# A change to a kernel

A Trainium2 kernel in Tile. Each change is traced through the code before it is run; then its result is given, and at the end why.

## The inputs

From the reference program:

~~~python
kernel_name = 'mk_gnn_preln_d1_gnn_r8_06bf6d'
_drawn_inputs = setup_inputs
def setup_inputs(seed: int=0):
    np.random.seed(seed)
    _w = jnp.asarray
    def _rec_inputs():
        import jax
        import jax.numpy as jnp
        _gk = jax.random.key(seed)
        x = -0.0003713 + 1 * jax.random.normal(jax.random.fold_in(_gk, 1), (12500, 256), jnp.float32)
        _s = jax.random.randint(jax.random.fold_in(_gk, 2), (100000,), 0, 12500, jnp.int32)
        _d = jax.random.randint(jax.random.fold_in(_gk, 3), (100000,), 0, 12500, jnp.int32)
        _loop = jnp.arange(12500, dtype=jnp.int32)
        src = jnp.concatenate([_s, _d, _loop])
        dst = jnp.concatenate([_d, _s, _loop])
        _o = jnp.argsort(dst, stable=True)
        src = src[_o]
        dst = dst[_o]
        edge_type_8 = jax.random.randint(jax.random.fold_in(_gk, 12), (212500,), 0, 8, jnp.int32)
        return (x, src, dst, edge_type_8)
    x, src, dst, edge_type_8 = _rec_inputs()
    def _L0_gnn_setup():
        import jax, jax.numpy as jnp
        import numpy as np
        N_NODES = 6250
        N_EDGES = 100000
        IN_FEAT = 256
        OUT_FEAT = 256
        NUM_RELS = 8
        ALPHA = 0.5
        key = jax.random.key(seed)
        k1, k2, k3, k4, k5, k6 = jax.random.split(key, 6)
        x = jax.random.normal(k1, (N_NODES, IN_FEAT), dtype=jnp.float32)
        edge_index = jax.random.randint(k2, (2, N_EDGES), 0, N_NODES, dtype=jnp.int64)
        edge_type = jax.random.randint(k3, (N_EDGES,), 0, NUM_RELS, dtype=jnp.int64)
        gain = float(np.sqrt(2.0))
        lim_w = gain * float(np.sqrt(6.0 / (IN_FEAT + OUT_FEAT)))
        weight = jax.random.uniform(k4, (NUM_RELS, IN_FEAT, OUT_FEAT), dtype=jnp.float32, minval=-lim_w, maxval=lim_w)
        loop_weight = jax.random.uniform(k5, (IN_FEAT, OUT_FEAT), dtype=jnp.float32, minval=-lim_w, maxval=lim_w)
        h_bias = jnp.zeros((OUT_FEAT,), dtype=jnp.float32)
        return {'edge_index': edge_index, 'x': x, 'edge_type': edge_type, 'weight': weight, 'h_bias': h_bias, 'loop_weight': loop_weight}
    _L0_gnn_all = _L0_gnn_setup()
    _L0_gnn_in = {k: v for k, v in _L0_gnn_all.items() if k in ('weight', 'h_bias', 'loop_weight')}
    del _L0_gnn_all
    return {'x': x, 'src': src, 'dst': dst, 'edge_type_8': edge_type_8, 'L0_gnn_weight': _L0_gnn_in['weight'], 'L0_gnn_h_bias': _L0_gnn_in['h_bias'], 'L0_gnn_loop_weight': _L0_gnn_in['loop_weight']}
def setup_inputs(seed=0):
    import zlib
    import numpy as np
    out = dict(_drawn_inputs(seed))
    spreads = {'L0_gnn_h_bias': (0.0, 0.31)}
    factors = {}
    for name, (base, spread) in spreads.items():
        noise = np.random.default_rng([zlib.crc32(name.encode()), seed]).standard_normal(out[name].shape)
        drawn = base * np.exp(spread * noise) if base else spread * noise
        out[name] = jnp.asarray(drawn.astype(out[name].dtype))
    for name, factor in factors.items():
        out[name] = (out[name] * factor).astype(out[name].dtype)
    return out
~~~

## The kernel

This version passes the check below. Parts that the changes do not touch are left out, as marked.

~~~python
import dataclasses
from contextlib import ExitStack
import concourse.bass as bass
import concourse.tile as tile
from concourse import mybir
from concourse.masks import make_identity, make_lower_triangular
from concourse._compat import with_exitstack
F32 = mybir.dt.float32
BF16 = mybir.dt.bfloat16
U8 = mybir.dt.uint8
I32 = mybir.dt.int32
AF = mybir.ActivationFunctionType
ALU = mybir.AluOpType
AX = mybir.AxisListType
PSUM = bass.MemoryType.PSUM
DRAM = bass.MemoryType.DRAM
SYNC_DEP = mybir.DependencyInfo(mybir.DependencyClass.Sync, mybir.DependencyReason.DATA)
DVE = mybir.EngineType.DVE
SP = mybir.EngineType.SP
ACT = mybir.EngineType.Activation
P = 128
EPS = 1e-5
ALPHA = 0.5
XG = 4
EDGES = 271
TURN = 16
RAW = 112
SPAN = TURN * EDGES
BEFORE = 6
WIDE = 312
SHIFT = 6
LASTS = 22
PLACES = 32
TURNS = 256
NEAR = 8
WIN = 22
REACH = ((0, 13), (0, 22))
GROUP = 128
SLOTS = 6
CLEARED = 3
RING = GROUP * SLOTS
MSGS = 66
AHEAD = 64
STARTED = 24
STEEP = 2
NARROW = 170
SLOPE = 5
NEXT = 24
CLOSE = 8
SINGLE = 28
FETCH = 4
SOURCES = 32
BY_SP = (0, 2)
HOLD = 8
FAR = 36
COUNTERS = 4
QUAD = 4
LEAD = 4
PAIR = 2
LAG = 1
BANKS = 4
DELAY = 6
# ... lines 63 to 68 stand in the diff
PREP = 232
LOADED = 20
EARLY = 44
SETTLE = 4
ROOM = 5
SHARE = 1.15
OVERDUE = 24
REGS = 16
class Plan:
    def __init__(self, N, E):
        U = PAIR * P
        first = RAW * U
        self.NU = NU = -(-E // U) if E <= first else RAW + -(-(E - first) // EDGES)
        self.EU = E - (NU - 1) * U if E <= first else E - first - (NU - RAW - 1) * EDGES
        self.NB = NB = 1 + -(-max(0, NU - RAW) // P)
        self.NT = NU * PAIR - (1 if self.EU <= P else 0)
        self.rate = N / E * EDGES
        s = 6.5 * (E / 4) ** 0.5 + EDGES
        lines = [(U, 0), (EDGES, first - RAW * EDGES)]
        last = (1.05 * EDGES, 1.05 * (first - RAW * EDGES) - 0.05 * E - 0.8 * EDGES + s)
        self.low = [(a * N / E, (b - s) * N / E) for a, b in [*lines, last]]
        self.high = [(a * N / E, (b + s) * N / E) for a, b in lines]
        self.starts = list(range(0, N, GROUP))
        self.ends = self.starts[1:] + [N]
        self.NG = len(self.starts)
        self.last = [
            min([NU - 1, *(int((e + 2 - b) / a) + 1 for a, b in self.low)]) for e in self.ends]
        self.last[-1] = NU - 1
        self.first = [
            max(0, min(int((s - WIN - 2 - b) / a) for a, b in self.high) - 1) if s else 0
            for s in self.starts]
        self.blocks = [
            [k for k in range(1, NB)
             if max(a * (RAW + P * (k - 1)) + b for a, b in self.low) <= e + NEAR
             and max(a * min(NU - 1, RAW + P * k - 1) + b for a, b in self.high) + WIN + LASTS + 2 >= s]
            for s, e in zip(self.starts[::XG], self.starts[XG::XG] + [N])]
        self.typed = min([q for q, b in enumerate(self.blocks) if b], default=len(self.blocks))
        assert XG * self.typed >= SLOTS
def general_path(tc, x, src, dst, etype, bias, out, h32, w, wl, ident):
    nc = tc.nc
    N, D = x.shape
    E = src.shape[0]
    KC = D // P
    R = w.shape[2] // D
    with tc.tile_pool(name="gd", bufs=1, space=DRAM) as gd, \
            tc.tile_pool(name="gc", bufs=1) as gc, \
            tc.tile_pool(name="gs", bufs=1) as gs, \
            tc.tile_pool(name="gp", bufs=1, space=PSUM) as gp:
        hx = gd.tile([N * R, D], F32, name="hx")
        acc = gd.tile([N + P, D], F32, name="gacc")
        before = gc.tile([P, P], F32, name="before")
        make_lower_triangular(nc, before, val=1.0, diag=False)
        spare = gc.tile([P, 1], F32, name="spare")
        nc.gpsimd.iota(spare, pattern=[[0, 1]], base=N, channel_multiplier=1,
                       allow_small_or_imprecise_dtypes=True)
        bias_bc = gc.tile([P, D], F32, name="bias_bc")
        nc.sync.dma_start(
            bias_bc, bass.AP(tensor=bias.tensor, offset=bias.offset, ap=[[0, P], [1, D]]))
        def at(a, start, n):
            return a[start : start + n] if isinstance(start, int) else a[bass.ds(start, n)]
        def nodes(d0, n):
            hr = gs.tile([P, D], F32, name="g_hr")
            nc.sync.dma_start(hr[:n], at(h32, d0, n))
            xr = gs.tile([P, D], F32, name="g_xr")
# ... lines 133 to 138 left out
            ph = gp.tile([P, D], F32, name="g_ph")
# ... lines 140 to 144 left out
            hs = gs.tile([P, R, D], F32, name="g_hs")
            for r in range(R):
                pr = gp.tile([P, D], F32, name="g_pr")
                for c in range(KC):
                    nc.tensor.matmul(
                        pr[:n], ht[:, c, :n], w[:, c, r * D : (r + 1) * D],
# ... lines 151 to 154 left out
        def edges(e0, n):
# ... lines 156 to 162 left out
            row = gs.tile([P, P], I32, name="g_row")
            nc.sync.dma_start(row[:n, :n], at(dst, e0, n).unsqueeze(0).to_broadcast([n, n]))
            same = gs.tile([P, P], F32, name="g_same")
            nc.vector.tensor_copy(same[:n, :n], row[:n, :n])
# ... lines 167 to 178 left out
                of[:n], c["s"][:n], float(R), c["t"][:n], op0=ALU.mult, op1=ALU.add)
            m = gs.tile([P, D], F32, name="g_m")
            nc.gpsimd.indirect_dma_start(
                out=m[:n], out_offset=None, in_=hx[:, :],
                in_offset=bass.IndirectOffsetOnAxis(ap=of[:n, 0:1], axis=0))
            ps = gp.tile([P, D], F32, name="g_ps")
            nc.tensor.matmul(ps[:n], same[:n, :n], m[:n], start=True, stop=True)
            ss = gs.tile([P, D], F32, name="g_ss")
            nc.vector.tensor_copy(ss[:n], ps[:n])
            nc.gpsimd.indirect_dma_start(
                out=acc[:, :], out_offset=bass.IndirectOffsetOnAxis(ap=to[:n, 0:1], axis=0),
                in_=ss[:n], in_offset=None, compute_op=ALU.add)
        for body, total in ((nodes, N), (edges, E)):
            if total // P:
                with tc.For_i(0, total // P * P, P) as i:
                    body(i, P)
            if total % P:
                body(total // P * P, total % P)
        nc.sync.dma_start(out, acc[:N])
@with_exitstack
def kernel_body(
    ctx: ExitStack,
    tc: tile.TileContext,
    x: bass.AP,
    src: bass.AP,
    dst: bass.AP,
    etype: bass.AP,
    weight: bass.AP,
    bias: bass.AP,
    loop_weight: bass.AP,
    out: bass.AP,
):
    nc = tc.nc
    N, D = x.shape
    E = src.shape[0]
    R = weight.shape[0]
    KC = D // P
    C = R * max(n for _, n in REACH)
    assert KC * R * WIN <= 512
    plan = Plan(N, E)
    NT = plan.NT
    U = PAIR * P
    NU = plan.NU
    EU = plan.EU
    NB = plan.NB
    TB, SB = (R - 1).bit_length(), SHIFT
    assert R == 1 << TB and N << (TB + SB) < 1 << 24
    assert RAW <= P and RAW % REGS == 0 and WIDE - U < 1 << SB and SPAN < N and P % TURN == 0 and BEFORE + EDGES < WIDE
    scale = ALPHA**0.5
    loop_scale = (1.0 - ALPHA) ** 0.5
    dram = ctx.enter_context(tc.tile_pool(name="dram", bufs=1, space=DRAM))
    h32 = dram.tile([N, D], F32, name="h32")
    h32_bytes = h32.bitcast(U8).rearrange("n d -> (n d)").unsqueeze(0)
    const = ctx.enter_context(tc.tile_pool(name="const", bufs=1))
    ident = const.tile([P, P], F32, name="ident")
    eps = const.tile([P, 1], F32, name="eps")
    ones = const.tile([P, 1], F32, name="ones")
    w = const.tile([P, KC, R * D], F32, name="w")
    wl = const.tile([P, KC, D], F32, name="wl")
    low = const.tile([P, NB], F32, name="low")
    high = const.tile([P, NB], F32, name="high")
    counts = const.tile([P, NB], F32, name="counts")
# ... lines 241 to 246 stand in the diff
    flag = const.tile([1, 1], I32, name="flag")
    NK = -(-N // RING)
    wraps = const.tile([P, NK], F32, name="wraps")
    def row_of(u):
        return (0, u) if u < RAW else (1 + (u - RAW) // P, (u - RAW) % P)
    def place_of(t):
        u, i = divmod(t, PAIR)
        half = 0 if PAIR * u + 1 == NT else PAIR - 1 - i
        b, row = row_of(u)
        return b, half, row
    with ExitStack() as main:
        ring = main.enter_context(tc.tile_pool(name="ringp", bufs=1))
        acc = ring.tile([P, KC, R, RING + 2 * WIN], F32, name="acc")
        ep = main.enter_context(tc.tile_pool(name="ep", bufs=1))
        rowp = main.enter_context(tc.tile_pool(name="rowp", bufs=ROWS))
        idx = main.enter_context(tc.tile_pool(name="idx", bufs=2))
        cols = main.enter_context(tc.tile_pool(name="cols", bufs=2))
        small = main.enter_context(tc.tile_pool(name="small", bufs=4))
        msgs = main.enter_context(tc.tile_pool(name="msgs", bufs=MSGS // PAIR))
        ohs = main.enter_context(tc.tile_pool(name="ohs", bufs=2 + LEAD // QUAD))
        early = main.enter_context(tc.tile_pool(name="early", bufs=1))
        marks = main.enter_context(tc.tile_pool(name="marks", bufs=1))
        selves = main.enter_context(tc.tile_pool(name="selves", bufs=SLOTS + 1))
        types = main.enter_context(tc.tile_pool(name="types", bufs=2))
        ps_e = main.enter_context(tc.tile_pool(name="ps_e", bufs=1, space=PSUM))
        banks = [ps_e.tile([P, 512], F32, name=f"ps{i}") for i in range(BANKS)]
        ps_c = main.enter_context(tc.tile_pool(name="ps_c", bufs=1, space=PSUM))
        fixed = ps_c.tile([P, 512], F32, name="fixed")
        iota_f = fixed[:, :C]
        packed = fixed[:, C : C + WIDE].bitcast(I32)
        assert C + WIDE <= 512
        ps_d = main.enter_context(tc.tile_pool(name="ps_d", bufs=1, space=PSUM))
        pt = ps_d.tile([P, 512], F32, name="pt")
        ps_o = main.enter_context(tc.tile_pool(name="ps_o", bufs=1, space=PSUM))
        outs = [ps_o.tile([P, 2, D], F32, name=f"po{i}") for i in range(2)]
        msg, oh, offsets, kind = {}, {}, {}, {}
        firsts, stops, loops, marked, typed, gidx, col = {}, {}, {}, {}, {}, {}, {}
        added, zeroed = {}, {}
        single, fetches = {}, {SP: [], ACT: []}
        counters = [tc.alloc_semaphore(f"rows{i}") for i in range(COUNTERS)]
        fetched, summed = {}, {}
        state = {"h32": None}
        runs = {}
        def in_run(kind, i, last):
            name, count = runs.get(kind, (None, 0))
            key = f"{kind}{count}"
            if last:
                if name is not None:
                    tc.declare_fence(i.ins, group=key)
                runs[kind] = (None, count + 1)
            else:
                tc.no_tile_sem_insts.add(i.ins.name)
                tc.add_to_no_dep_group(key, i.ins)
                runs[kind] = (key, count)
            return i
        def load_indices(b):
            nat = {name: ep.tile([P, WIDE + 1], I32, name=f"nat_{name}") for name in "std"}
            if b == 0:
                for name, a in (("s", src), ("d", dst), ("t", etype)):
                    nc.sync.dma_start(nat[name][:, :U], bass.AP(
                        tensor=a.tensor, offset=a.offset, ap=[[U, P], [1, U]]))
                return nat
            rows_ = min(P, NU - RAW - (b - 1) * P)
            first = RAW * U + (b - 1) * P * EDGES
            begins = [first + r * EDGES - BEFORE for r in range(rows_)]
            full = sum(e + WIDE + 1 <= E for e in begins)
            spans = [first + k * SPAN for k in range(-(-rows_ // TURN))]
            nat["spans"] = small.tile([P, 2], I32, name="spans")
# ... lines 315 to 319 left out
            for name, a, more in (("s", src, 0), ("d", dst, 1), ("t", etype, 0)):
# ... lines 321 to 324 left out
                for r in range(full, rows_):
# ... lines 326 to 330 left out
            for k, e in enumerate(spans):
                n = min(TURN, rows_ - k * TURN)
# ... lines 333 to 336 left out
        def turned(got, cols, to):
            def turn():
                for i in range(PAIR):
                    half = slice(i * P, (i + 1) * P)
                    in_run("turns", nc.tensor.transpose(
# ... lines 342 to 350 left out
        def kept_sources(b, got):
            def keep():
                single[b] = idx.tile([P, P], I32, name="single")
                nc.vector.tensor_single_scalar(
                    single[b], got["sf"][:, :P], float(D * 4), op=ALU.mult)
# ... lines 356 to 364 left out
        def sources(b, got):
            if b == 0:
                def copy():
                    nc.vector.tensor_copy(work_tile(got, "sf", 2)[:, :U], got["s"][:, :U])
                return [copy, *turned(
# ... lines 370 to 373 left out
            def spans():
                got["from_"] = small.tile([P, 1], F32, name="from_")
                nc.vector.tensor_tensor(got["from_"], got["spans"][:, 0:1], steps, op=ALU.add)
                got["kept"] = small.tile([P, 1], F32, name="kept")
# ... lines 378 to 382 left out
            def stays():
                nc.vector.tensor_scalar(
                    work_tile(got, "stay", 1), got["rise"], 0.0, None, op0=ALU.is_equal)
                firsts[b] = small.tile([P, 1], F32, name="firsts")
# ... lines 387 to 411 left out
        def last_edges(b, got):
# ... lines 413 to 434 left out
            def number():
                got["ends"] = small.tile([P, 1], F32, name="number")
                nc.vector.tensor_reduce(got["ends"], got["end"][:, :EDGES], AX.X, ALU.add)
                stops[b] = small.tile([P, 1], F32, name="ends")
                nc.vector.tensor_tensor(stops[b], firsts[b], got["ends"], op=ALU.add)
            def kept():
# ... lines 441 to 443 left out
                loops[b] = small.tile([P, 2, PLACES + LASTS], BF16, name="loops")
# ... lines 445 to 448 left out
            def begins():
                at = small.tile([P, LASTS], I32, name="at")
# ... lines 451 to 457 left out
        def columns(b, got):
            halves = [(slice(i * P, (i + 1) * P), o, n)
                      for i, (o, n) in enumerate(REACH if b < NB - 1 else ((0, WIN), (0, WIN)))]
            def bases():
                if b == 0:
                    got["first"] = got["d"][:, 0:1]
                else:
                    up = small.tile([P, 1], I32, name="up")
                    nc.vector.tensor_single_scalar(
                        up, got["rest"][:, 0:1], TB, op=ALU.logical_shift_right)
                    got["first"] = small.tile([P, 1], F32, name="first")
                    nc.vector.tensor_tensor(got["first"], up, got["from_"], op=ALU.add)
                got["base"] = small.tile([P, 1], F32, name="base")
                nc.vector.tensor_scalar(
                    got["base"], got["first"], low[:, b : b + 1], high[:, b : b + 1],
# ... lines 473 to 500 left out
            def offs():
                off = small.tile([P, 1], F32, name="off")
                nc.vector.tensor_tensor(off, got["from_"], got["base"], op=ALU.subtract)
                got["add"] = small.tile([P, PAIR], F32, name="add")
                for i, (_, o, _) in enumerate(halves):
# ... lines 506 to 508 left out
            def fits():
                fit = got["fit"] = small.tile([P, 1], F32, name="fit")
# ... lines 511 to 513 left out
                far = small.tile([P, 4], F32, name="far")
                nc.vector.tensor_tensor(far[:, 0:1], got["first"], got["base"], op=ALU.subtract)
# ... lines 516 to 528 left out
            def moved():
                work_tile(got, "col", 2)
                for i, (h, _, _) in enumerate(halves):
# ... lines 532 to 545 left out
            def sum_():
                got["valid"] = small.tile([P, 1], F32, name="valid")
# ... lines 548 to 559 left out
        def places(b, got):
            def wraps_():
                got["wrapped"] = small.tile([P, NK], F32, name="wrapped")
                nc.vector.tensor_scalar(
                    got["wrapped"], wraps, got["base"][:, 0:1], None, op0=ALU.is_lt)
            def turns():
                got["turns"] = small.tile([P, 1], F32, name="turns")
                nc.vector.tensor_reduce(got["turns"], got["wrapped"], AX.X, ALU.add)
            def position():
                got["pos"] = small.tile([P, 1], F32, name="pos")
# ... lines 570 to 574 left out
            def keep():
                place[b] = small.tile([1, P], I32, name="offs")
                nc.vector.tensor_copy(place[b], pt[0:1, :P])
            return [wraps_, turns, position, lambda: shared(turn, [(2, keep)], wait=SETTLE)]
        def verdict(got):
            def count():
                got["count"] = small.tile([P, 1], F32, name="count")
                nc.vector.tensor_reduce(got["count"], counts, AX.X, ALU.add)
            def total():
                nc.tensor.matmul(pt[0:1, 0:1], got["count"], ones, start=True, stop=True)
            def differs():
                nc.vector.tensor_scalar(flag, pt[0:1, 0:1], float(E), None, op0=ALU.not_equal)
            def compare():
                shared(total, [(2, differs)], wait=SETTLE)
            return [count, compare]
        place = {}
        jobs, active, writes, background = [], [], [], []
        done = {"norm": 0, "weights": False, "late": [], "tile": None, "free": 0, "step": False}
        def shared(first, then, ready=lambda: True, wait=0):
            if done["tile"] is None:
                first()
                for _, f in then:
                    f()
                return
            jobs.append((first, list(then), ready, done["tile"] + wait, done["step"]))
        def advance(t):
            if active:
                at, f, _ = active[0]
                if t is None and writes:
                    writes.pop(0)[2]()
                elif (t is None or at <= t) and not writes:
                    active.pop(0)
                    f()
                    if not active:
                        done["free"] = done["tile"] + ROOM
                return
            for k, (first, then, ready, at, of_step) in enumerate(jobs):
                if ready() and (t is None or max(at, done["free"]) <= t):
                    jobs.pop(k)
                    first()
                    active.extend((done["tile"] + d, f, of_step) for d, f in then)
                    return
        def step():
            while held():
                advance(None)
            done["step"] = True
            background.pop(0)[1]()
            done["step"] = False
        def held():
            return any(j[-1] for j in active) or any(j[-1] for j in jobs)
        def prepare(b):
            got = {}
            return [
                lambda: got.update(load_indices(b)), *sources(b, got), *last_edges(b, got),
                *columns(b, got), *places(b, got), *(verdict(got) if b == NB - 1 else [])]
        pieces = []
        for d in range(0, N, XG * P):
            k = min(XG, (N - d) // P)
            pieces += [(d, k, P)] if k else []
            if (N - d) // P < XG and (N - d) % P:
                pieces.append((d + k * P, 1, N - d - k * P))
        def rows_of(a, i):
# ... lines 637 to 653 stand in the diff
            stats, parts = bunch[0], bunch[1:]
            bunch.clear()
            rows_ = [(row, n) for r, n, _ in parts for row in r]
            k = len(rows_)
            halves = stats[:, :k, :].rearrange("p k (h c) -> p k h c", h=2)
            both = small.tile([P, 2 * BATCH, 3], F32, name="both")
            nc.vector.tensor_tensor(both[:, :k, :], halves[:, :, 0, :], halves[:, :, 1, :], op=ALU.add)
            spread = small.tile([P, 2 * BATCH], F32, name="spread")
            nc.vector.tensor_tensor(
                spread[:, :k], halves[:, :, 0, 1], halves[:, :, 1, 1], op=ALU.subtract)
            nc.vector.scalar_tensor_tensor(
                spread[:, :k], spread[:, :k], D / 4.0, spread[:, :k], op0=ALU.mult, op1=ALU.mult)
            nc.vector.tensor_tensor(spread[:, :k], spread[:, :k], both[:, :k, 2], op=ALU.add)
            rstd = small.tile([P, 2 * BATCH], F32, name="rstd")
            nc.scalar.activation(rstd[:, :k], spread[:, :k], AF.Sqrt, bias=eps, scale=1.0 / D)
            shift = small.tile([P, 2 * BATCH], F32, name="shift")
            def after():
                nc.vector.reciprocal(rstd[:, :k], rstd[:, :k])
                nc.vector.scalar_tensor_tensor(
                    shift[:, :k], both[:, :k, 1], -0.5, rstd[:, :k], op0=ALU.mult, op1=ALU.mult)
                for j, (row, n) in enumerate(rows_):
                    nc.scalar.activation(
                        row, row, AF.Relu, bias=shift[:n, j : j + 1], scale=rstd[:n, j : j + 1])
                for _, _, then in parts:
                    if then is not None:
                        then()
            return [after]
        xts = {}
        def load_rows(i):
            if i < len(pieces):
                _, k, n = pieces[i]
                xts[i] = rowp.tile([P, XG, D], F32, tag="rows", name="xt")
                nc.sync.dma_start(xts[i][:n, :k, :], rows_of(x, i))
        def norm_rows(i):
            d, k, n = pieces[i]
            xt = xts.pop(i)
            def rest():
                nc.sync.dma_start(rows_of(h32, i), xt[:n, :k, :])
                load_rows(i + ROWS - 2)
            moments([xt[:n, j, :] for j in range(k)], n, rest)
        def room(t):
            both = msgs.tile([P, PAIR, D], F32, name="msg")
            for i in range(PAIR):
                msg[t + i] = both[:, i, :]
        def single_rows(t):
            return (t % SINGLE == SINGLE - 1 and t + 2 * NEAR < NT
                    and state["h32"] is not None and t // QUAD * QUAD >= state["h32"] + LATE)
        def begin_fetch(t):
            if t not in msg:
                room(t - t % PAIR)
            fetched[t] = len(fetched)
            for k, r in enumerate(range(0, P, SOURCES)):
                engine = SP if k in BY_SP else ACT
                fetches[engine].append((
                    done["tile"] + HOLD,
                    lambda r=r, engine=engine: load_sources(t, r, engine)))
        def gather(t):
            if t % PAIR == 0 and t not in msg:
                room(t)
            if t % QUAD:
                kind[t] = kind[t - 1]
            else:
                kind[t] = "h" if state["h32"] is not None and t >= state["h32"] + LATE else "x"
            table = {"h": h32, "x": x}[kind[t]]
            b, i, u = place_of(t)
            if single_rows(t) and t not in fetched and t - done["tile"] >= FAR:
# ... lines 720 to 723 left out
            i = nc.gpsimd.indirect_dma_start(
                out=msg[t], out_offset=None, in_=table[:, :],
# ... lines 726 to 733 left out
        def load_sources(t, r0, engine):
            b, _, u = place_of(t)
            _, vals = nc.values_load_multi_w_load_instructions(
                single[b][u : u + 1, r0 : r0 + SOURCES], engines=[engine],
                min_val=0, max_val=(N - 1) * D * 4,
# ... lines 739 to 741 left out
            def fetch_row(i, v):
                j = queue.dma_start(
                    msg[t][r0 + i : r0 + i + 1, :].bitcast(U8), h32_bytes[:, bass.ds(v, D * 4)])
# ... lines 745 to 747 left out
                if i == 0 and k >= COUNTERS:
                    tc.add_manual_dep(
                        j.ins, summed[k - COUNTERS], SYNC_DEP, reason="counter is at rest")
            for i, v in reversed(list(enumerate(vals))):
                fetches[engine].insert(0, (0, lambda i=i, v=v: fetch_row(i, v)))
        def fetch(n):
            for list_ in fetches.values():
                for _ in range(n):
                    if list_ and list_[0][0] <= done["tile"]:
                        list_.pop(0)[1]()
# ... lines 758 to 773 left out
        def load_offsets(u0):
            n = min(REGS, NU - u0)
            b, q = row_of(u0)
            _, vals = nc.values_load_multi_w_load_instructions(
                place[b][0:1, q : q + n], engines=[DVE], min_val=0, max_val=RING - 1,
                skip_runtime_bounds_check_because="clamped to the ring where it is computed")
            for i, v in enumerate(vals):
                offsets[u0 + i] = v
        def edge_sums(t):
            m, o = msg.pop(t), oh.pop(t)
# ... lines 784 to 790 left out
            free = added.get(t // PAIR - BANKS)
            if i == 0 and free is not None and latest["pe"] is not None:
                tc.add_manual_dep(latest["pe"], free.name, SYNC_DEP, reason="bank is free")
            if i == 0 and latest["pe"] is not None:
# ... lines 795 to 799 left out
            for c in range(KC):
# ... lines 801 to 803 left out
                in_run("sums", j, end and c == KC - 1)
# ... lines 805 to 813 left out
        def add_sums(u, ps):
            empty = []
            for g in range(1, plan.NG):
                if plan.first[g] == u:
                    while plan.first[g] and (g, "slot") not in zeroed:
                        advance(None)
                    empty += [zeroed.pop(k) for k in [k for k in zeroed if k[0] == g]]
            a = acc[:, :, :, bass.ds(offsets.pop(u), WIN)]
# ... lines 822 to 832 left out
        def turn_nodes(g, pool):
            n = plan.ends[g] - plan.starts[g]
            pst = pt[:, : KC * P].rearrange("p (c d) -> p c d", c=KC)
            def turn():
                rows_ = got["h", g // XG][:, g % XG, :]
                for c in range(KC):
                    in_run("turns", nc.tensor.transpose(
                        pst[:, c, :n], rows_[:n, c * P : (c + 1) * P], ident[:n, :n]), c == KC - 1)
# ... lines 841 to 844 left out
        def begin(g):
# ... lines 846 to 849 left out
            def own(r):
# ... lines 851 to 854 left out
                in_run("own", i, r == R - 1)
                if r == R - 1:
                    zeroed[g, "slot"] = i.ins
            def write():
                for r in range(R):
                    writes.append((g, 0.42, lambda r=r: own(r)))
            shared(turn, [(2, write), (2, keep)], lambda: q in typed)
        def mark(q):
# ... lines 863 to 865 left out
            for k, b in enumerate(plan.blocks[q]):
                m = marks.tile([P, 2, XG * GROUP], BF16, tag=f"mark{k}", name="mark")
                for i, edge in enumerate((firsts[b], stops[b])):
                    in_run("marks", nc.vector.tensor_scalar(
                        m[:, i, :], line, edge, float(-plan.starts[XG * q]),
                        op0=ALU.subtract, op1=ALU.is_ge), b == plan.blocks[q][-1] and i == 1)
                marked[q].append((b, m))
        def find_types(q):
            def find():
                parts = [(b, m, i) for b, m in marked.pop(q) for i in range(2)]
                for b, m, i in parts:
                    in_run("types", nc.tensor.matmul(
# ... lines 878 to 891 left out
            def spread():
                nc.tensor.matmul(pt, ones_b[:LASTS], marked.pop(q), start=True, stop=True)
# ... lines 894 to 898 left out
        def load_groups(name, table, q):
# ... lines 900 to 903 left out
            rows_ = got[name, q] = rowp.tile([P, XG, D], F32, tag="rows", name=f"{name}r")
            if full:
                nc.sync.dma_start(
                    rows_[:, :full, :],
                    table[d0 : d0 + full * P].rearrange("(k p) d -> p k d", p=P))
            if rest:
                nc.sync.dma_start(rows_[:rest, full, :], table[d0 + full * P : d1])
        def group_ahead(g):
# ... lines 912 to 917 left out
            if g == 0:
                work.append((0.0, lambda: load(0)))
            if q < plan.typed:
# ... lines 921 to 923 left out
                work.append((0.4, turned_nodes))
            if k == XG - 2:
                work.append((0.0, lambda: load(q + 1)))
# ... lines 927 to 932 left out
        def group_work(g):
# ... lines 934 to 936 left out
            def product(r, c):
# ... lines 938 to 943 left out
                else:
                    lhs, rhs = acc[:, c, r, s0 : s0 + n], w[:, c, r * D : (r + 1) * D]
                i = nc.tensor.matmul(got["out", g][:n], lhs, rhs, start=(r == R and c == 0),
                                     stop=(r == R - 1 and c == KC - 1))
                latest["pe"] = in_run(
                    "loops" if r == R else "products", i, r >= R - 1 and c == KC - 1).ins
                if (r, c) == (R, 0) and g < 2:
                    tc.add_manual_dep(i.ins, done["bias"], SYNC_DEP, reason="one engine at a time")
# ... lines 952 to 954 left out
            def finish():
                q, k = divmod(g, XG)
                rows_ = got["x", q]
                nc.vector.tensor_add(rows_[:n, k, :], rows_[:n, k, :], outs[g % 2][:n, 1, :])
                nc.vector.tensor_add(rows_[:n, k, :], rows_[:n, k, :], got["out", g][:n])
                if XG * (q + 1) >= plan.NG:
                    nc.sync.dma_start(out[d0 : d0 + n], rows_[:n, k, :])
                elif k == XG - 1:
                    first = plan.starts[XG * q]
                    nc.sync.dma_start(
                        out[first : d0 + n].rearrange("(k p) d -> p k d", p=P), rows_)
# ... lines 966 to 979 left out
            def last():
                done["late"].append((done["tile"] + REST, finish))
            work = []
            for r in [R, *range(R)]:
                for c in range(KC):
                    work.append((0.55, lambda r=r, c=c: product(r, c)))
            work.append((0.0, last))
            return work
        with tc.manual_schedule():
# ... lines 989 to 995 left out
            tid = small.tile([P, NB], I32, name="tid")
# ... lines 997 to 1001 left out
            nc.vector.memset(ones, 1.0)
            nc.vector.memset(ones_b, 1.0)
            nc.vector.memset(zero, 0.0)
            head = len(sources(0, {}))
            for f in load[1 : 1 + head]:
                f()
            for t in range(min(STARTED, NT)):
                gather(t)
            gathered = min(STARTED, NT)
            for bound, lines in ((low, plan.low), (high, plan.high)):
                whole = small.tile([P, NB], I32, name="whole")
                f = small.tile([P, NB], F32, name="bound_f")
                nc.vector.tensor_scalar(f, tid, *lines[0], op0=ALU.mult, op1=ALU.add)
                for a, b in lines[1:]:
                    other = small.tile([P, NB], F32, name="bound_o")
                    nc.vector.tensor_scalar(other, tid, a, b, op0=ALU.mult, op1=ALU.add)
                    nc.vector.tensor_max(f, f, other)
                nc.vector.tensor_scalar(
                    whole, f, 0.0, float(max(0, N - WIN)), op0=ALU.max, op1=ALU.min)
                nc.vector.tensor_copy(bound, whole)
            turn = small.tile([P, 1], I32, name="turn")
            nc.vector.tensor_single_scalar(turn, tid[:, 0:1], TURN - 1, op=ALU.bitwise_and)
            for column, a, b in ((steps, EDGES - U, -BEFORE), (most, -U, SPAN)):
                nc.vector.tensor_scalar(
                    column, turn, float(a), float(b), op0=ALU.mult, op1=ALU.add)
            nc.vector.tensor_scalar(
                limit, tid[:, 0:1], float(row_of(NU - 1)[1]), float(-P if NT % PAIR else 0),
                op0=ALU.is_equal, op1=ALU.mult)
            nc.vector.tensor_scalar(limit, limit, float(U), None, op0=ALU.add)
            nc.vector.tensor_copy(line, iota_i)
            nc.vector.tensor_copy(iota_f, line[:, 1 : C + 1])
            for f in load[1 + head :]:
                f()
            nc.vector.memset(acc[:, :, :, RING:].rearrange("p c r d -> p (c r) d"), 0.0)
            for g in range(min(CLEARED, plan.NG)):
                clear(g)
            background += [(4 * (g - CLEARED), lambda g=g: clear(g))
                           for g in range(CLEARED, min(SLOTS, plan.NG))]
            def load_weights():
                bias_in = got["bias"] = rowp.tile([P, XG, D], F32, tag="rows", name="biasr")[:, 0, :]
                nc.sync.dma_start(
                    bias_in, bass.AP(tensor=bias.tensor, offset=bias.offset, ap=[[0, P], [1, D]]))
                for c in range(KC):
                    nc.sync.dma_start(
                        w[:, c, :].rearrange("p (r o) -> p r o", r=R),
                        weight[:, c * P : (c + 1) * P, :].rearrange("r p o -> p r o"))
                    nc.sync.dma_start(wl[:, c, :], loop_weight[c * P : (c + 1) * P, :])
            def scale_weights():
                for o in outs:
                    i = nc.vector.tensor_copy(o[:, 1, :], got["bias"])
                done["bias"] = i.ins.name
                for c in range(KC):
                    nc.scalar.mul(w[:, c, :], w[:, c, :], scale)
                    nc.scalar.mul(wl[:, c, :], wl[:, c, :], loop_scale)
                done["weights"] = True
            def norms_end(t):
                state["h32"] = t + AHEAD
                load_weights()
                background.append((t + 6, scale_weights))
                background.sort(key=lambda a: a[0])
            def blocks_ahead(t):
                for b in range(1, NB):
                    if t == max(0, PAIR * (RAW + P * (b - 1)) - PREP):
# ... lines 1065 to 1076 stand in the diff
            late = done["late"]
            next_group = 0
            load_offsets(0)
            after = []
            for i in range(min(FIRST, len(pieces) - 1)):
                norm_rows(i)
                if i % 2:
                    after += close()
                if len(after) > 1:
                    after.pop(0)()
            after += close()
            done["norm"] = min(FIRST, len(pieces) - 1)
            for t in range(0, 2 * BATCH, BATCH):
                after += batch(t)
                while len(after) > 1:
                    after.pop(0)()
            for t in range(0, min(NT, LEAD + 1), QUAD):
                onehots(t)
            for t in range(NT):
                done["tile"] = t
                if t + FAR >= gathered and single_rows(t + FAR):
                    begin_fetch(t + FAR)
                while gathered < min(NT, goal(t)):
                    gather(gathered)
                    gathered += 1
                fetch(FETCH)
                blocks_ahead(t)
                credit = min(0.0, credit) + SHARE - (0.52 if t % PAIR else 0.0)
                for f in after:
                    f()
                after = []
                if t % BATCH == BATCH - 1:
                    if done["norm"] < len(pieces):
# ... lines 1110 to 1115 stand in the diff
                            norm_rows(done["norm"])
                            done["norm"] += 1
                            if t % BATCH % 2 or NT <= 400 or done["norm"] == len(pieces):
                                after += close()
                    if NT <= 400:
                        for f in after:
                            f()
                        after = []
                    if done["norm"] == len(pieces):
                        for f in after:
                            f()
                        after = []
                        norms_end(t)
                if t % QUAD == 2 and t + LEAD + QUAD - 2 < NT:
                    onehots(t + LEAD + QUAD - 2)
                    credit -= 0.89
                if t % (PAIR * REGS) == 0 and t // PAIR + REGS < NU:
                    load_offsets(t // PAIR + REGS)
                ps = edge_sums(t)
                while late and late[0][0] <= t:
                    late.pop(0)[1]()
                    credit -= 0.83
                advance(t)
                while writes and credit > 0:
                    _, cost, f = writes.pop(0)
                    credit -= cost
                    f()
                if active:
                    advance(t)
                if not active:
                    advance(t)
                while (background and background[0][0] <= t and not held()
                       and (credit > 0 or background[0][0] <= t - OVERDUE)):
                    step()
                    credit -= 0.65
                budget = total = 0.0
                for _, until, c, _ in queue:
                    total += c
                    budget = max(budget, total / max(1, until - t) + 1e-9)
                while queue and (budget > 0 and t >= queue[0][0] or t >= queue[0][1]):
                    _, _, c, f = queue.pop(0)
                    budget -= c
                    f()
                if t % PAIR == PAIR - 1 or t == NT - 1:
                    waiting.append((t // PAIR, ps))
                while waiting and (len(waiting) > LAG or t == NT - 1):
                    u, ps = waiting.pop(0)
                    add_sums(u, ps)
                    while (next_group < plan.NG and plan.last[next_group] <= u
                           and (done["weights"] or (NT <= 400 and done["norm"] == len(pieces)))):
                        g = next_group
                        while background and NT <= 400:
                            step()
                        until = PAIR * (plan.first[g + SLOTS] - 3) - REST if g + SLOTS < plan.NG else NT - 1
                        ready = t + max(0, min(DELAY, NT - 1 - t - 2 * DELAY))
                        if g >= plan.NG - SOON:
                            ready = min(ready, t + 1)
                        until = max(ready, min(until, ready + int(GROUP / plan.rate * PAIR)))
                        if g >= plan.NG - SOON:
                            until = min(until, ready + DELAY)
                        if g and g % SLOTS == 0:
                            wrap(g)
                        work = [] if g else group_ahead(0)
# ... lines 1179 to 1181 left out
                        for c, f in work:
                            queue.append((ready, until, c, f))
# ... lines 1184 to 1189 left out
            while queue or late:
                if late:
                    late.pop(0)[1]()
                else:
                    queue.pop(0)[3]()
    with tc.If(state["general"]):
        general_path(tc, x, src, dst, etype, bias, out, h32, w, wl, ident)
_INS = ['x', 'src', 'dst', 'edge_type_8', 'L0_gnn_weight', 'L0_gnn_h_bias', 'L0_gnn_loop_weight']
def kernel(**inputs):
# ... lines 1199 to 1205 left out
    for name in _INS:
        a = _np.ascontiguousarray(inputs[name])
        arrays[f"in_{name}_dram"] = a
        args.append(nc.dram_tensor(f"in_{name}_dram", a.shape, _mybir.dt.from_np(a.dtype), kind="ExternalInput").ap())
    shape = tuple(inputs["x"].shape)
    args.append(nc.dram_tensor("out_0_dram", shape, _mybir.dt.float32, kind="ExternalOutput").ap())
# ... lines 1212 to 1215 left out
~~~

## The check

Each version is built for the chip and then run in the instruction-level simulator with its race detector on. The run must end, and the outputs must be finite and agree with the reference within bounds. A version can fail by a data race, a semaphore race, a deadlock, NaN or inf, wrong values, a read of memory that it has not written, or a refusal by the build. The simulator fills memory that was never written with NaN and refuses most reads of bytes that still belong to an earlier tile. Tile gives a tile its slot at its first write; tiles of one tag take their slots in the order in which the code first writes them, while other ready work may be reordered; a deadlock over slots is found when the kernel is built. The race detector takes semaphore waits and drains, with what follows from them, as order. Queue order serves between TensorE's matmuls and transposes, except in the row-tile case below; on another engine it does not order a compute instruction's write after an earlier compute instruction's read, whatever the distance. It also counts as data races, when nothing orders them, two engines on one PSUM bank and 32-partition quadrant, reads included; two matmuls from different row tiles of one tiling mode into one bank and quadrant; and two Pool instructions in which different Q7 cores both read or both write the same 16 partitions, the cores being counted from each operand's start partition. A wait on an engine's compute instruction covers its earlier compute instructions. Most reads of SBUF or PSUM bytes last written under another tensor's name are refused, padding included.

## Change 1, to the kernel above

~~~diff
--- before.py
+++ after.py
@@ -63,6 +63,7 @@
 REST = 3
 SOON = 8
 BATCH = 4
+SHARED = 3
 ROWS = 6
 FIRST = 4
 LATE = 8
@@ -241,6 +242,7 @@
     line = const.tile([P, XG * GROUP], F32, name="line")
     ones_b = const.tile([P, P], BF16, name="ones_b")
     zero = const.tile([P, 1], F32, name="zero")
+    unused = const.tile([P, D], F32, name="unused")
     steps = const.tile([P, 1], F32, name="steps")
     most = const.tile([P, 1], F32, name="most")
     limit = const.tile([P, 1], F32, name="limit")
@@ -637,17 +639,31 @@
             d, k, n = pieces[i]
             return a[d : d + k * n].rearrange("(k p) d -> p k d", p=n)
         bunch = []
-        def moments(rows_, n, then):
+        def moments(rows_, n, then, begun=None):
             if not bunch:
-                bunch.append(small.tile([P, 2 * BATCH, 6], F32, name="stats"))
+                bunch.append(small.tile([P, 2 * BATCH, 6], F32, name="stats") if begun is None else begun)
                 if n < P:
                     nc.vector.memset(bunch[0], 0.0)
             stats = bunch[0]
+            here = rows_ if begun is None else rows_[:-SHARED]
             for row in rows_:
                 k = sum(len(r) for r, _, _ in bunch[1:])
-                in_run("stats", nc.vector.bn_stats(stats[:n, k, :], row), row is rows_[-1])
+                if begun is None or len(bunch) - 1 < len(here):
+                    in_run("stats", nc.vector.bn_stats(stats[:n, k, :], row), row is here[-1])
                 bunch.append(([row], n, None))
             bunch.append(([], n, then))
+        def moments_by_scalar(stats, rows_, first):
+            n = len(rows_)
+            slots = stats[:, first : first + n, :]
+            nc.vector.memset(slots, 0.0)
+            for k, row in enumerate(rows_):
+                nc.scalar.activation(
+                    unused, row, AF.Identity, scale=1.0 / D, accum_out=slots[:, k, 1:2])
+            for k, row in enumerate(rows_):
+                nc.scalar.activation(
+                    unused, row, AF.Square, bias=slots[:, k, 1:2], scale=-1.0,
+                    accum_out=slots[:, k, 2:3])
+            nc.scalar.copy(slots[:, :, 4], slots[:, :, 1])
         def close():
             if not bunch:
                 return []
@@ -1065,12 +1081,20 @@
                         for k, f in enumerate(prepare(b)):
                             background.append((t + ((LOADED if b > 1 else EARLY) + k if k else 0), f))
                         background.sort(key=lambda a: a[0])
+            begun = {}
+            def raw(t, n):
+                return [t + i for i in range(n) if kind.get(t + i) == "x"]
             def batch(t, n=BATCH):
                 done["scaled"] = t + n
-                ts = [t + i for i in range(n) if kind.get(t + i) == "x"]
+                ts = raw(t, n)
                 if ts:
-                    moments([msg[i] for i in ts], P, None)
+                    moments([msg[i] for i in ts], P, None, begun.pop(t, None))
                 return close()
+            def begin_batch(t):
+                ts = raw(t, 2 * BATCH)
+                if len(ts) == 2 * BATCH and not begun:
+                    begun[t] = small.tile([P, 2 * BATCH, 6], F32, name="stats")
+                    moments_by_scalar(begun[t], [msg[i] for i in ts[-SHARED:]], len(ts) - SHARED)
             queue = []
             waiting = []
             credit = 0.0
@@ -1110,6 +1134,7 @@
                         after = batch(t + 1 + BATCH)
                     elif done["scaled"] <= t + 1 + 2 * BATCH:
                         after = batch(done["scaled"], 2 * BATCH)
+                        after.append(lambda t=done["scaled"]: begin_batch(t))
                 elif done["norm"] < len(pieces):
                     for i in range(1 if NT > 400 else 20):
                         if done["norm"] < len(pieces):
~~~

### Trace

1. The hunks, in order.
 - Constant `SHARED = 3`.
 - A const tile `unused` [P, D] F32, 1 KiB per partition.
 - `moments` takes `begun`, a stats tile already begun, and skips `bn_stats` for the last three rows. New `moments_by_scalar` fills slots of a stats tile on ScalarE, reading `msg` rows and writing `unused`.
 - `batch` pops `begun`; new `raw` lists the tiles of kind "x", and new `begin_batch` allocates a `stats` tile from `small` (bufs=4).
 - The main loop appends a call of `begin_batch` to `after`.
 - No PSUM bank and no explicit semaphore is touched.

2. When does `begin_batch` run? The indents of the last hunk put `batch(t + 1 + BATCH)` under `done["norm"] < len(pieces)`, and the 8-wide batch under the first `elif`, both inside `t % BATCH == BATCH - 1`. So `begin_batch` is queued only after all pieces are normed. It runs at the next tile through `for f in after: f()`. The default `t=done["scaled"]` is evaluated after `batch` has set `done["scaled"] = t + n`, so it names the next batch's start.

 First trip: at some t with t % 4 == 3 the last 4-wide call was made at t-4 with start t+1, leaving scaled = t+5. The test t+5 <= t+9 holds, `batch(t+5, 8)` runs without a begun tile, and scaled becomes t+13. At t+1, `begin_batch(t+13)` runs. At t+4 the test t+13 <= t+13 holds, and `batch(t+13, 8)` pops that key; scaled becomes t+21. At t+5, `begin_batch(t+21)` runs. At t+8, t+21 <= t+17 fails; at t+12 it holds and the key is popped. Keys and widths match on each trip.

3. Could the list of rows differ between beginning and finishing? `begin_batch` demands all eight tiles with kind "x". `kind` is set at gather time and no printed line removes or changes it, so `raw(t, 8)` gives the same eight later. Near the switch to "h" the count is below eight, nothing begins, and `begun.pop(t, None)` gives None, the old path. `msg[i]` for each is present: it is popped only in `edge_sums`, and t0 lies beyond the current tile.

4. Row numbering in `moments` with a begun tile. `bunch` starts with one element, so at row j, `len(bunch) - 1` is j. `here` has 5 rows, so rows 0 to 4 take `bn_stats`, and k counts 0 to 4. For j = 5, 6, 7 the test `5 < 5` and so on is false. The begun slots are `first = 8 - 3 = 5`, thus 5, 6, 7, and the rows are `ts[-3:]`. They agree. Is the run "stats" closed? `row is here[-1]` is true at j = 4, the same object since slicing a list keeps its elements, so `declare_fence` is reached. No open run leaks into the next call. With `begun is None`, `here` is `rows_` and the old behaviour stands.

5. The arithmetic in `close()`. It views each slot as two halves of (count, mean, squared deviation sum) and forms `both` as their sum. ScalarE gives slot 1 = sum(x/D) = the mean, slot 4 = copy of it, slot 2 = sum((mean - x)^2), and the memset leaves 0, 3, 5 at zero. Then `both[1]` = 2·mean, times -0.5 gives -mean; `spread` = 0·D/4 + the full sum; `scale=1.0 / D` gives the variance. This equals the split form. The sign in Square is immaterial. Counts at 0 enter `both[:, :, 0]`, which nothing printed uses. Whether the accumulator output adds to old contents or replaces them, the memset to zero makes both equal. Values hold.

6. Were all stats bytes written before `both` reads them? Slots 5 to 7 are memset in full, slots 0 to 4 are written by `bn_stats`, k = 8 covers exactly these. `unused` is only written, never read. Nothing unwritten is met.

7. The chain on ScalarE: three Identity, three Square, one copy. Square k reads `slots[:, k, 1:2]` as bias, just written by the accumulator of an earlier ScalarE instruction. The Trainium skill's VectorE page warns that such an accumulator output read by the next instruction with no semaphore comes back stale. Here none of these instructions is put into `in_run`, so they are neither in `no_tile_sem_insts` nor in a no-dependency group; Tile tracks the read after write on `slots` and places the wait. The memset on VectorE before the ScalarE writes is tracked likewise.

8. Is the in-place Relu on `row` ordered after the new ScalarE reads of the same row? Queue order on ScalarE would not serve. VectorE's `both` reads slots 1, 2, 4 and waits for the Squares and the copy; `rstd` and `shift` follow from `both`; Relu takes `bias=shift` and waits for VectorE. The read of the row completes before the accumulator value that `both` waits for. So the order is Square, `both`, `shift`, Relu, all by waits. That closes the race, and the slot's next gather comes after the Relu and the matmul that reads it.

9. Are the raw rows landed when ScalarE reads? The gather's tail lines are left out. Were it grouped by pair or quad, t0 is a multiple of 4 (t % 4 == 3 gives t+13 a multiple of 4), and all eight `kind` entries exist, so every pair and quad of the eight is already issued in full. The older `bn_stats` read in `batch` relies on the same tile dependency.

10. Writes to `unused` follow one another on ScalarE only, with no reader between. This is write after write on one engine on a tile whose accesses Tile tracks; no other engine touches it.

11. Slots of tag `stats`: 4. One begun tile is outstanding (`not begun`), and the next stats tile is made only after that one's `close()`. Its first write, the memset, takes the slot four back, whose readers precede it in program order. Could ScalarE stall in a circle? It waits on gathers issued earlier in the program; those wait for matmuls of tiles some 66 earlier, whose Relus stand earlier on ScalarE. Program order gives no cycle under `manual_schedule`.

12. Legality: Identity and Square take an SBUF fp32 row of 256 elements, a [P, 1] fp32 bias, immediate scales and a [P, 1] accumulator output, all in SBUF. The ScalarE page grants each. `slots[:, :, 4]` is a [P, 3] strided view. Space grows by 1 KiB per partition; the total cannot be formed, since many `ep`, `idx` and `cols` tiles are left out, so a refusal there is the remaining doubt.

13. Weighing: the riskiest new access is the raw read of `msg` rows by Square ahead of the in-place Relu; it is closed by `both` reading slot 2 before `shift` feeds `bias=shift[:n, j : j + 1]`. Indices, keys and arithmetic agree. A smaller doubt remains over space and unseen builder handling of the accumulator. The forecast is a pass.

Verdict before the run: it passes the check (chance of passing: 80 in 100).

### Result

The version passed the check.

## Why change 1 passed

A near version read memory that it had not written, or went out of bounds:

~~~text
RuntimeError: Attempt to read data for sbuf tensor stats_1339 (id: 233) accessed memory that's potentially conflicting with
  - stats_1156 (line 644, id: 202)
~~~

From that version to this one:

~~~diff
--- before.py
+++ after.py
@@ -656,5 +656,5 @@
             n = len(rows_)
             slots = stats[:, first : first + n, :]
-            nc.vector.memset(slots[:, :, 5], 0.0)
+            nc.vector.memset(slots, 0.0)
             for k, row in enumerate(rows_):
                 nc.scalar.activation(
~~~

The place most likely to break was the set of stats fields that ScalarE leaves alone. For its three rows it writes only fields 1, 2 and 4 of each slot: `accum_out=slots[:, k, 1:2]`, `accum_out=slots[:, k, 2:3]` and `nc.scalar.copy(slots[:, :, 4], slots[:, :, 1])`. Yet `close()` reads all six: `both` adds `halves[:, :, 0, :]` and `halves[:, :, 1, :]`, counts in fields 0 and 3 included, although no printed line uses the summed count.

`nc.vector.memset(slots, 0.0)` writes all six fields under the new tile's name before that read.

The near version cleared only `slots[:, :, 5]`, so fields 0 and 3 of slots 5 to 7 still held an earlier `stats` tile's bytes. The message names just that: a read of `stats_1339` meeting `stats_1156`. Both bear the name of one tag in `small`, whose slots are reused. It does not name the reading instruction; likely it is the `both` addition.

The deciding rule is the check's: most reads of SBUF or PSUM bytes last written under another tensor's name are refused. It comes from the check as stated and the message, not from a skill page.

The in-place Relu is safe because its `bias=shift[:n, j : j + 1]` descends from `both`, which needs the ScalarE sums.

On a chip. No chip run of this version is shown, and a pass in the simulator leaves that open.

The trace in hindsight. The forecast was right. Step 6 decided it: "Slots 5 to 7 are memset in full, slots 0 to 4 are written by `bn_stats`". Step 5 had already set down that the memset leaves fields 0, 3 and 5 at zero and that the counts enter `both`. Step 13 then ranked the Relu order as the riskiest access; the near version shows that the unwritten fields were the sharper risk.

Steps 9 and 11 leaned on left-out gather lines and on a slot argument made in words; the pass settles both for this build, and the space doubt of step 12.

To carry over. When a change replaces an instruction that fills a whole record with ones that fill some fields, list every field the consumer's slice reads, even those whose result is discarded, and find the write under the new tile's name for each.
